# A change to a kernel

A Trainium2 kernel in Tile. Each change is traced through the code before it is run; then its result is given, and at the end why.

## The inputs

From the reference program:

~~~python
kernel_name = 'mk_conv_attn_hybrid_d2_conv_nchw128_12d5b2'
~~~

The reference program's inputs, by name, type and shape:

~~~text
x: float32 [4, 128, 64, 64]
L0_conv_ln_w: float32 [128]
L0_conv_ln_b: float32 [128]
L0_conv_lc_fc1_w: float32 [128, 1, 3, 3]
L0_conv_lc_fc1_b: float32 [128]
L0_conv_lc_ln_w: float32 [128]
L0_conv_lc_ln_b: float32 [128]
L0_conv_lc_fc2_w: float32 [128, 128]
L0_conv_lc_fc2_b: float32 [128]
L0_conv_in_proj_w: float32 [128, 32]
L0_conv_conv1d_w: float32 [64, 4]
L0_conv_conv1d_b: float32 [64]
L0_conv_x_proj_w: float32 [34, 64]
L0_conv_dt_proj_w: float32 [64, 2]
L0_conv_dt_proj_b: float32 [64]
L0_conv_A_log: float32 [64, 16]
L0_conv_D_skip: float32 [64]
L0_conv_out_proj_w: float32 [32, 64]
L0_conv_proj_w: float32 [128, 128]
L0_conv_proj_b: float32 [128]
L0_conv_skip_scale: float32 [1]
L1_attn_W_qkv: float32 [128, 384]
L1_attn_b_qkv: float32 [384]
L1_attn_W_proj: float32 [128, 128]
L1_attn_b_proj: float32 [128]
L1_ffn_router_w: float32 [128, 8]
L1_ffn_router_b: float32 [8]
L1_ffn_expert_w: float32 [8, 128, 128]
L1_ffn_expert_b: float32 [8, 128]
~~~

## The kernel

This version passes the check below. Parts that the changes do not touch are left out, as marked.

~~~python
from collections import deque
from contextlib import ExitStack
import concourse.bass as bass
import concourse.tile as tile
from concourse import mybir
from concourse.masks import make_identity
from concourse._compat import with_exitstack
F32 = mybir.dt.float32
F32R = mybir.dt.float32r
I32 = mybir.dt.int32
AF = mybir.ActivationFunctionType
ALU = mybir.AluOpType
AX = mybir.AxisListType
PSUM = bass.MemoryType.PSUM
P = 128
C = 128
EPS = 1e-5
BLK = 512
NT = BLK // P
IMG = 64
DI = 64
NST = 16
DH = 32
NH = 4
NE = 8
ATT_SCALE = 1.0 / (128.0**0.5)
SCORE_MAX = 50.0
VALUE_MAX = 1e12
@with_exitstack
def conv_mamba_attn_moe_kernel(ctx: ExitStack, tc: tile.TileContext, t: dict):
    nc = tc.nc
    x, out = t["x"], t["out"]
    B, _, L = x.shape
    NB = L // BLK
    NTILE = L // P
    ROWS = BLK // IMG
    const = ctx.enter_context(tc.tile_pool(name="const", bufs=1))
    small = ctx.enter_context(tc.tile_pool(name="small", bufs=4))
    dram = ctx.enter_context(tc.tile_pool(name="dram", bufs=2, space=bass.MemoryType.DRAM))
    tsave = dram.tile([B, P, NTILE * C], F32, name="tsave", bufs=1)
    setup = ExitStack()
    scratch = setup.enter_context(tc.tile_pool(name="scratch", bufs=1))
    def load(name, shape=None, src=None, eng=nc.sync, pool=const):
        src = t[name] if src is None else src
        w = pool.tile(list(shape or src.shape), F32, name=f"w_{name}")
        eng.dma_start(out=w, in_=src)
        return w
    ident = const.tile([P, P], F32, name="ident")
    make_identity(nc, ident)
    ones = const.tile([1, P], F32, name="ones")
    nc.gpsimd.memset(ones, 1.0)
    mhalf = const.tile([P, NT], F32, name="mhalf")
    nc.gpsimd.memset(mhalf, -0.5)
    rev = const.tile([P, NE], F32, name="rev")
# ... lines 55 to 69 left out
    taps = const.tile([P, 9, P], F32, name="taps")
    for k in range(9):
        nc.vector.tensor_scalar_mul(taps[:, k, :], ident, fc1w[:, k : k + 1])
    inxc = const.tile([P, 2, P], F32, name="inxc")
# ... lines 74 to 76 left out
    amat = const.tile([P, NST], F32, name="amat")
    nc.scalar.activation(amat, alog, AF.Exp)
    nc.vector.tensor_scalar_mul(amat, amat, -1.0)
    wdt = const.tile([P, P], F32, name="wdt")
    crow = const.tile([P, C], F32, name="crow")
    general = const.tile([1, 1], I32, name="general")
    with (
        tc.tile_pool(name="bound", bufs=1) as bd,
        tc.tile_pool(name="ps_w", bufs=2, space=PSUM) as ps_w,
    ):
        pw = ps_w.tile([P, P], F32, name="pw")
        nc.tensor.matmul(pw, lhsT=xdt, rhs=dtT, start=True, stop=True)
        nc.vector.tensor_copy(wdt, pw)
        pw = ps_w.tile([P, P], F32, name="pw")
        nc.tensor.matmul(pw[0:1, :], lhsT=bvc, rhs=wp, start=True, stop=True)
        crow1 = bd.tile([1, C], F32, name="crow1")
        nc.vector.tensor_add(crow1, pw[0:1, :], bp)
        pw = ps_w.tile([P, P], F32, name="pw")
        nc.tensor.matmul(pw, lhsT=ones, rhs=crow1, start=True, stop=True)
        nc.vector.tensor_copy(crow, pw)
        sq = bd.tile([P, 2 * NH + 1], F32, name="sq")
        nc.vector.memset(sq, 0.0)
        bsq = bd.tile([DH, 2 * NH], F32, name="bsq")
        for i, (w, bias) in enumerate(((wqn, bqn), (wkn, bkn))):
            for h in range(NH):
                r = slice(DH * h, DH * h + DH)
                pw = ps_w.tile([P, P], F32, name="pw")
                nc.tensor.matmul(pw[0:DH, 0:DH], lhsT=w[:, r], rhs=w[:, r], start=True, stop=True)
                g = bd.tile([DH, DH], F32, name="g", bufs=2)
                nc.vector.tensor_copy(g, pw[0:DH, 0:DH])
                pw = ps_w.tile([P, P], F32, name="pw")
# ... lines 108 to 110 left out
                k = NH * i + h
                nc.vector.tensor_reduce(sq[0:DH, k : k + 1], g, AX.X, ALU.add)
                nc.vector.tensor_copy(bsq[:, k : k + 1], bias[r, :])
        nc.vector.tensor_mul(bsq, bsq, bsq)
        g = bd.tile([P, C], F32, name="gv")
        nc.vector.tensor_mul(g, wv, wv)
        nc.vector.tensor_reduce(sq[:, 2 * NH : 2 * NH + 1], g, AX.X, ALU.add)
        col1 = bd.tile([P, 1], F32, name="col1")
        nc.vector.memset(col1, 1.0)
        pw = ps_w.tile([P, P], F32, name="pw")
        nc.tensor.matmul(pw[0:1, 0 : 2 * NH + 1], lhsT=col1, rhs=sq, start=True, stop=True)
        norm = bd.tile([1, 2 * NH + 1], F32, name="norm")
        nc.vector.tensor_copy(norm, pw[0:1, 0 : 2 * NH + 1])
        pw = ps_w.tile([P, P], F32, name="pw")
        nc.tensor.matmul(pw[0:1, 0 : 2 * NH], lhsT=col1[0:DH, :], rhs=bsq, start=True, stop=True)
        bnorm = bd.tile([1, 2 * NH], F32, name="bnorm")
        nc.vector.tensor_copy(bnorm, pw[0:1, 0 : 2 * NH])
        power = bd.tile([1, 4 * NH], F32, name="power")
        nc.gpsimd.memset(power[:, 0 : 2 * NH], 0.125)
        nc.gpsimd.memset(power[:, 2 * NH :], 0.5)
        wn = bd.tile([1, 2 * NH], F32, name="wn")
        nc.gpsimd.tensor_tensor(wn, norm[:, 0 : 2 * NH], power[:, 0 : 2 * NH], ALU.pow)
        nc.gpsimd.tensor_tensor(bnorm, bnorm, power[:, 2 * NH :], ALU.pow)
        most = bd.tile([1, 2 * NH], F32, name="most")
        nc.vector.scalar_tensor_tensor(most, wn, 1.001 * float(C) ** 0.5, bnorm, ALU.mult, ALU.add)
        score = bd.tile([1, NH], F32, name="score")
        nc.vector.tensor_mul(score, most[:, 0:NH], most[:, NH:])
        fine = bd.tile([1, NH + 1], F32, name="fine")
# ... lines 139 to 142 left out
        ok = bd.tile([1, 1], F32, name="ok")
        nc.vector.tensor_reduce(ok, fine, AX.X, ALU.min)
        nc.vector.tensor_scalar(ok, ok, -1.0, 1.0, ALU.mult, ALU.add)
        nc.vector.tensor_copy(general, ok)
    setup.close()
    def any_scores(whole, tok):
        wq, wk, bq, bk, bv, bp = (load(k, pool=whole) for k in ("wq", "wk", "bq", "bk", "bv", "bp"))
        def normalised(src, psum):
            st = small.tile([P, NT, 6], F32, name="st")
            mv = small.tile([P, NT, 2], F32, name="mv")
            for j in range(NT):
                nc.vector.bn_stats(out=st[:, j, :], in_=src[:, j, :])
            for j in range(NT):
                nc.vector.bn_aggr(out=mv[:, j, :], in_=st[:, j, :])
            rs = small.tile([P, NT], F32, name="rs")
            nc.gpsimd.tensor_scalar_add(rs, mv[:, :, 1], EPS)
            nc.gpsimd.tensor_tensor(rs, rs, mhalf, ALU.pow)
            xt = tok.tile([P, NT, C], F32, name="xt")
            for j in range(NT):
                nc.vector.tensor_scalar(
                    xt[:, j, :], src[:, j, :], mv[:, j, 0:1], rs[:, j : j + 1], ALU.subtract, ALU.mult
                )
            return transposed(xt, psum)
        def transposed(src, psum):
            ps = psum.tile([P, BLK], F32, tag="work", name="ps_t")
            for j in range(NT):
                nc.tensor.transpose(ps[:, j * P : (j + 1) * P], src[:, j, :], ident)
            return ps
        def summed(ps, terms):
            for i, (lhsT, rhs) in enumerate(terms):
                nc.tensor.matmul(ps, lhsT=lhsT, rhs=rhs, start=i == 0, stop=i == len(terms) - 1)
        def experts(o, t_tok, xf, lg):
            if True:
                with (
                    tc.tile_pool(name="moe", bufs=2) as moe,
                    tc.tile_pool(name="ps_ex", bufs=2, space=PSUM) as ps_ex,
                    tc.tile_pool(name="ps_moe", bufs=2, space=PSUM) as psum,
                ):
                    wide = [P, NTILE, NE]
                    def routed(name, last=NE):
                        return moe.tile([P, NTILE, last], F32, name=name, bufs=1)
# ... lines 184 to 187 left out
                    nc.scalar.activation(pr, pr, AF.Exp)
                    nc.vector.tensor_reduce(m, pr, AX.X, ALU.add)
                    nc.vector.reciprocal(m, m)
                    nc.vector.tensor_mul(pr, pr, m.to_broadcast(wide))
                    revb = rev[:, None, :].to_broadcast(wide)
                    def largest(src, tag):
                        top, f, pick = routed(f"top{tag}", 1), routed(f"f{tag}", 1), routed(f"pick{tag}")
                        nc.vector.tensor_reduce(top, src, AX.X, ALU.max)
                        nc.vector.tensor_tensor(pick, src, top.to_broadcast(wide), ALU.is_equal)
                        nc.vector.tensor_mul(pick, pick, revb)
                        nc.vector.tensor_reduce(f, pick, AX.X, ALU.max)
                        nc.vector.tensor_tensor(pick, pick, f.to_broadcast(wide), ALU.is_equal)
                        return top, pick
                    top1, pick1 = largest(pr, 1)
                    rest = routed("rest")
                    nc.vector.scalar_tensor_tensor(rest, pick1, -2.0, pr, ALU.mult, ALU.add)
                    top2, pick2 = largest(rest, 2)
                    nc.vector.tensor_add(pick1, pick1, pick2)
# ... lines 206 to 210 left out
                    for i in range(NB):
                        for j in range(NT):
                            k = NT * i + j
                            ex = ps_ex.tile([P, NE, C], F32, name="ex")
# ... lines 215 to 222 left out
                            for e in range(NE):
                                nc.vector.scalar_tensor_tensor(
                                    acc, ex[:, e, :], pr[:, k, e : e + 1], acc, ALU.mult, ALU.add
                                )
                        ps = psum.tile([P, BLK], F32, tag="work", name="ps_p")
# ... lines 228 to 231 left out
                        prT = moe.tile([NE, BLK], F32, name="prT")
                        nc.scalar.copy(prT, ps[0:NE, :])
                        ps = psum.tile([P, BLK], F32, tag="work", name="ps_f")
# ... lines 235 to 240 left out
                        res = moe.tile([P, BLK], F32, name="res")
                        nc.scalar.copy(res, ps)
                        nc.sync.dma_start(out=o[:, i * BLK : (i + 1) * BLK], in_=res)
        def layer1_any(o, t_tok, xa):
            with ExitStack() as es:
                att = es.enter_context(tc.tile_pool(name="att", bufs=1))
                qT = [att.tile([P, L], F32, name=f"qT{hp}") for hp in range(2)]
                kT = [att.tile([P, L], F32, name=f"kT{hp}") for hp in range(2)]
                v = att.tile([P, NTILE, NH, 2 * DH], F32, name="v")
                nc.gpsimd.memset(v[:, :, :, DH:], 1.0)
                lg = att.tile([P, NTILE, NE], F32, name="lg")
                with tc.tile_pool(name="ps_qkv", bufs=4, space=PSUM) as psum:
                    for i in range(NB):
                        s = slice(i * BLK, (i + 1) * BLK)
                        for hp in range(2):
                            for dst, w, bias in ((qT, wq, bq), (kT, wk, bk)):
                                ps = psum.tile([P, BLK], F32, tag="work", name="ps_qk")
# ... lines 258 to 261 left out
                        ps = psum.tile([P, NT, NH, DH], F32, tag="work", name="ps_v")
# ... lines 263 to 268 left out
                xf = whole.tile([P, L], F32, tag="xcm", name="xf")
                with (
                    tc.tile_pool(name="sm", bufs=2) as sm,
                    tc.tile_pool(name="ps_sc", bufs=3, space=PSUM) as ps_sc,
                    tc.tile_pool(name="ps_av", bufs=1, space=PSUM) as ps_av,
                    tc.tile_pool(name="ps_att", bufs=1, space=PSUM) as psum,
                ):
                    def row_max(qb):
                        mx = sm.tile([P, NH, NT, NB], F32, name="mx")
                        for hp in range(2):
                            for j in range(NT):
                                k = NT * qb + j
                                for kb in range(NB):
                                    sc = ps_sc.tile([P, 2, BLK], F32, tag="sc", name="sc1")
# ... lines 283 to 293 left out
                        neg = sm.tile([P, NH, NT], F32, name="neg")
                        nc.vector.tensor_reduce(neg, mx, AX.X, ALU.max, negate=True)
                        for h in range(NH):
                            r = 64 * (h % 2) + DH
                            ps = psum.tile([P, BLK], F32, tag="work", name="ps_m")
# ... lines 299 to 306 left out
                    def attended(qb, sums):
                        s = slice(qb * BLK, (qb + 1) * BLK)
                        for hp in range(2):
                            av = ps_av.tile([P, BLK], F32, name="av")
                            for k in range(NTILE):
                                sc = ps_sc.tile([P, 2, BLK], F32, tag="sc", name="sc2")
# ... lines 313 to 318 left out
                                pT = sm.tile([P, 2, BLK], F32, name="pT")
# ... lines 320 to 326 left out
                            avs = sm.tile([P, BLK], F32, name=f"avs{hp}")
                            nc.scalar.copy(avs, av)
                            sums.append(avs)
                    def closed(qb, sums):
                        ao = tok.tile([P, NT, NH, DH], F32, name="ao", bufs=1)
                        for j in range(NT):
                            ps = psum.tile([P, NH, 2 * DH], F32, tag="work", name="ps_a")
# ... lines 334 to 338 left out
                            rden = small.tile([P, NH, 1], F32, name="rden")
# ... lines 340 to 343 left out
                        aT = sm.tile([P, BLK], F32, name="aT", bufs=1)
                        nc.scalar.copy(aT, transposed(ao.rearrange("p j h d -> p j (h d)"), psum))
                        ps = psum.tile([P, NT, C], F32, tag="work", name="ps_o")
# ... lines 347 to 351 left out
                        ps = psum.tile([P, NT, NE], F32, tag="work", name="ps_r")
# ... lines 353 to 364 left out
                    for qb in range(NB):
                        ahead = row_max(qb + 1) if qb + 1 < NB else iter(())
                        sums = []
                        for _ in attended(qb, sums):
                            next(ahead, None)
                        for _ in ahead:
                            pass
                        closed(qb, sums)
                experts(o, t_tok, xf, lg)
        return layer1_any, normalised
    last = {}
    def queued(ins):
        e = ins.ins.engine
        if e in last:
            tc.add_manual_dep(
                ins.ins, last[e],
                mybir.DependencyInfo(mybir.DependencyClass.NoSync, mybir.DependencyReason.DATA),
                reason="order",
            )
        last[e] = ins.ins.name
        return ins
    class Queue:
        def __init__(self, engine):
            self.engine = engine
        def __getattr__(self, name):
            op = getattr(self.engine, name)
            return lambda *args, **kw: queued(op(*args, **kw))
    tensor, vector, scalar, gpsimd, sync = (
        Queue(e) for e in (nc.tensor, nc.vector, nc.scalar, nc.gpsimd, nc.sync)
    )
    def mm(out, lhsT, rhs, start=True, stop=True):
        tensor.matmul(out, lhsT=lhsT, rhs=rhs, start=start, stop=stop)
    def summed(ps, terms):
        for i, (lhsT, rhs) in enumerate(terms):
            mm(ps, lhsT, rhs, i == 0, i == len(terms) - 1)
    outgoing = []
    def send(out, in_, slots=1):
        outgoing.append([slots, out, in_])
    def flush():
        for entry in outgoing:
            entry[0] -= 1
            if entry[0] == 0:
                sync.dma_start(out=entry[1], in_=entry[2])
        outgoing[:] = [entry for entry in outgoing if entry[0]]
    main = ExitStack()
    def pool(name, bufs=1, space=None):
        return main.enter_context(
            tc.tile_pool(name=name, bufs=bufs, **({} if space is None else {"space": space}))
        )
    mix, att, side = pool("mix"), pool("att"), pool("side")
    ps_sc, ps_av, ps_y = pool("ps_sc", 2, PSUM), pool("ps_av", 1, PSUM), pool("ps_y", 1, PSUM)
    ps_work = pool("ps_work", 1, PSUM)
    def work(lane, shape=None):
        return ps_work.tile(shape or [P, BLK], F32, tag=f"work{lane}", name=f"ps_{lane}")
    def tmp(lane, name, shape=None):
        return side.tile(shape or [P, BLK], F32, tag=f"tmp{lane}", name=name, bufs=4)
    def transposed(lane, src):
        ps = work(lane)
        for j in range(NT):
            tensor.transpose(ps[:, j * P : (j + 1) * P], src[:, j, :], ident)
        return ps
    def by_tile(src):
        return src.rearrange("p (j c) -> p j c", c=P)
    def normalised(lane, src):
        st = small.tile([P, NT, 6], F32, name=f"st{lane}")
        mv = small.tile([P, NT, 2], F32, name=f"mv{lane}")
        for j in range(NT):
            vector.bn_stats(out=st[:, j, :], in_=src[:, j, :])
        for j in range(NT):
            vector.bn_aggr(out=mv[:, j, :], in_=st[:, j, :])
        rs = small.tile([P, NT], F32, name=f"rs{lane}")
        gpsimd.tensor_scalar_add(rs, mv[:, :, 1], EPS)
        gpsimd.tensor_tensor(rs, rs, mhalf, ALU.pow)
        shift = small.tile([P, NT], F32, name=f"shift{lane}")
        gpsimd.tensor_mul(shift, mv[:, :, 0], rs)
        gpsimd.tensor_scalar_mul(shift, shift, -1.0)
        yield
        yield
        xt = tmp(lane, "xt", [P, NT, C])
        for j in range(NT):
            scalar.activation(
                xt[:, j, :], src[:, j, :], AF.Identity, bias=shift[:, j : j + 1],
                scale=rs[:, j : j + 1],
            )
        yield
        return xt
    group_of, y0_of, xn_of, pairs_of, in_of, gated, kqv = {}, {}, {}, {}, {}, {}, {}
    IMAGE = "p (r w) -> p r w"
    def load_x(src, i, name):
        xs = side.tile([P, BLK], F32, tag="xs", name=name, bufs=4)
        sync.dma_start(out=xs, in_=src[:, i * BLK : (i + 1) * BLK])
        return xs
    def group_norm(b):
        gst = small.tile([P, NB, 6], F32, name="gst", bufs=1)
        ahead = [load_x(x[b], i, "xg") for i in range(2)]
        yield
        yield
        for i in range(0, NB, 2):
            now = ahead
            if i + 2 < NB:
                ahead = [load_x(x[b], i + 2 + u, "xg") for u in range(2)]
            yield
            for u in range(2):
                vector.bn_stats(out=gst[:, i + u, :], in_=now[u])
            yield
        gmv = small.tile([P, 2], F32, name="gmv", bufs=1)
        vector.bn_aggr(out=gmv, in_=gst)
        ps = work("Y")
        mm(ps[:, 0:1], gmat, gmv[:, 0:1])
        yield
        gm = small.tile([P, 1], F32, name="gm", bufs=2)
        vector.tensor_copy(gm, ps[:, 0:1])
        gd = small.tile([P, 1], F32, name="gd", bufs=1)
        vector.tensor_sub(gd, gmv[:, 0:1], gm)
        gv = small.tile([P, 1], F32, name="gv", bufs=1)
        vector.scalar_tensor_tensor(gv, gd, gd, gmv[:, 1:2], ALU.mult, ALU.add)
        yield
        ps = work("Y")
        mm(ps[:, 0:1], gmat, gv)
        yield
        gr = small.tile([P, 1], F32, name="gr", bufs=2)
        vector.tensor_scalar_add(gr, ps[:, 0:1], EPS)
        gpsimd.tensor_tensor(gr, gr, mhalf[:, 0:1], ALU.pow)
        group_of[b] = gm, gr
        yield
    def first_norm(b, i, lane):
        gn = load_x(x[b], i, "gn")
        yield
        gm, gr = group_of[b]
        yield
        yield
        vector.tensor_scalar(gn, gn, gm, gr, ALU.subtract, ALU.mult)
        yield
        ps = transposed(lane, by_tile(gn))
        yield
        xt = yield from normalised(lane, by_tile(ps))
        ps = transposed(lane, xt).rearrange(IMAGE, w=IMG)
        yield
        y0 = mix.tile([P, ROWS + 2, IMG + 2], F32, name="y0", bufs=4)
        gpsimd.memset(y0[:, :, 0:1], 0.0)
        gpsimd.memset(y0[:, :, IMG + 1 : IMG + 2], 0.0)
        inner = slice(1, 1 + IMG)
        scalar.activation(y0[:, 1 : 1 + ROWS, inner], ps, AF.Identity, bias=lnb, scale=lnw)
        if i == 0:
            gpsimd.memset(y0[:, 0, inner], 0.0)
        else:
            above = y0_of[b, i - 1]
            scalar.activation(
                above[:, ROWS + 1, inner], ps[:, 0, :], AF.Identity, bias=lnb, scale=lnw
            )
            gpsimd.tensor_copy(y0[:, 0, inner], above[:, ROWS, inner])
        if i == NB - 1:
            gpsimd.memset(y0[:, ROWS + 1, inner], 0.0)
        y0_of[b, i] = y0
        yield
    def y0_rows(b, i, dr=1, dc=1):
        return y0_of[b, i][:, dr : dr + ROWS, dc : dc + IMG]
    def conv(b, i):
        cm = tmp("Y", "cm")
        h = work("Y") if b == 0 else cm
        hr = h.rearrange(IMAGE, w=IMG)
        def tap(k):
            y0 = y0_rows(b, i, k // 3, k % 3)
            w = fc1w[:, k : k + 1]
            if b == 0:
                mm(hr, taps[:, k, :], y0, k == 0, k == 8)
            elif k == 0:
                vector.tensor_scalar(hr, y0, w, fc1b, ALU.mult, ALU.add)
            else:
                vector.scalar_tensor_tensor(hr, y0, w, hr, ALU.mult, ALU.add)
        for k in range(0, 9, 2):
            if b:
                yield
            tap(k)
            if k < 8:
                tap(k + 1)
            if b == 0:
                yield
                if k == 8:
                    scalar.activation(cm, h, AF.Identity, bias=fc1b)
            yield
        ps = transposed("Y", by_tile(cm))
        yield
        xt = yield from normalised("Y", by_tile(ps))
        ps = transposed("Y", xt)
        yield
        g = tmp("Y", "g")
        scalar.activation(g, ps, AF.Gelu, bias=lcb, scale=lcw)
        yield
        ps = work("Y")
        mm(ps, fc2T, g)
        yield
        cm = tmp("Y", "cm")
        vector.scalar_tensor_tensor(
            cm.rearrange(IMAGE, w=IMG), ps.rearrange(IMAGE, w=IMG), fc2b, y0_rows(b, i),
            ALU.add, ALU.add,
        )
        yield
        ps = transposed("Y", by_tile(cm))
        yield
        xt = yield from normalised("Y", by_tile(ps))
        ps = transposed("Y", xt)
        yield
        xn = mix.tile([P, 3 + BLK], F32, name="xn", bufs=3)
        scalar.activation(xn[:, 3:], ps, AF.Identity, bias=lnb, scale=lnw)
        if i == 0:
            gpsimd.memset(xn[:, 0:3], 0.0)
        else:
            gpsimd.tensor_copy(xn[:, 0:3], xn_of[b, i - 1][:, BLK : BLK + 3])
        xn_of[b, i] = xn
        pairs = mix.tile([P, 2, 2 + BLK], F32, name="pairs")
        for p in range(2):
            for late in range(2):
                send(
                    pairs[DI * late : DI * late + DI, p, :],
                    xn[DI * p : DI * p + DI, late : late + 2 + BLK],
                )
        pairs_of[b, i] = pairs
        yield
        yield
        yield
    def inputs(b, i, p):
        xn, pairs = xn_of[b, i], pairs_of[b, i]
        r = slice(DI * p, DI * p + DI)
        ps = work("Y")
        summed(ps, [(inxc[:, j, :], pairs[:, p, 2 * j : 2 * j + BLK]) for j in range(2)])
        pz = work("X")
        mm(pz, inz[r, :], xn[r, 3 : 3 + BLK])
        yield
        xin = mix.tile([P, BLK], F32, name="xin", bufs=2)
        scalar.activation(xin, ps, AF.Silu, bias=cb)
        zs = mix.tile([P, BLK], F32, name="zs", bufs=4)
        scalar.activation(zs, pz, AF.Silu)
        yield
        pb = work("X")
        mm(pb[0:DI, :], wbc, xin)
        ps = work("Y")
        mm(ps, wdt, xin)
        yield
        bc = tmp("Y", "bc")[0:DI, :]
        scalar.copy(bc, pb[0:DI, :])
        bcd = dram.tile([2, NST, 2 * BLK], F32, name="bcd", bufs=4)
        send(bcd.rearrange("c n (k q) -> (c n k) q", k=2), bc, 2)
        e = tmp("Y", "e")
        scalar.activation(e, ps, AF.Abs, bias=dtb)
        scalar.activation(e, e, AF.Exp, scale=-1.0)
        ln = tmp("Y", "ln")
        scalar.activation(ln, e, AF.Ln, bias=1.0)
        delta = mix.tile([P, BLK], F32, name="delta", bufs=2)
        scalar.activation(delta, ps, AF.Relu, bias=dtb)
        yield
        yield
        du = mix.tile([P, BLK], F32, name="du", bufs=2)
        lost = du
        gpsimd.tensor_scalar(lost, e, 1.0, -1.0, ALU.add, ALU.add)
        gpsimd.tensor_sub(lost, e, lost)
        gpsimd.tensor_add(ln, ln, lost)
        gpsimd.tensor_add(delta, delta, ln)
        gpsimd.tensor_mul(du, delta, xin)
        in_of[b, i, p] = xin, zs, delta, du, bcd
        yield
        yield
        yield
    states = [mix.tile([P, 2, NST], F32, name=f"state{k}") for k in range(2)]
    def fetched(b, i, p, n):
        bcd = in_of[b, i, p][4]
        w = mix.tile([P, 2, BLK], F32, name="rows", bufs=4)
        sync.dma_start(
            out=w.rearrange("p k q -> p (k q)"),
            in_=bcd[:, n, :][None].to_broadcast([DI, 2, 2 * BLK]),
        )
        return w
    def decayed(b, i, p, n):
        da = mix.tile([P, BLK], F32, name="da", bufs=2)
        scalar.activation(da, in_of[b, i, p][2], AF.Exp, scale=amat[:, n : n + 1])
        return da
    def scan(b, i, p, n, w, da):
        du = in_of[b, i, p][3]
        h = mix.tile([P, BLK], F32, name="h", bufs=3)
        vector.tensor_mul(h, w[:, 0, :], du)
        vector.tensor_tensor_scan(
            out=h, data0=da, data1=h, initial=0.0 if i == 0 else states[b % 2][:, p, n : n + 1],
            op0=ALU.mult, op1=ALU.add,
        )
        hc = mix.tile([P, BLK], F32, name="hc", bufs=5)
        vector.tensor_mul(hc, w[:, 1, :], h)
        return h, hc
    def scanned(b, i, p, y):
        xin, zs, delta, du, bcd = in_of.pop((b, i, p))
        vector.scalar_tensor_tensor(xin, xin, dsk, y, ALU.mult, ALU.add)
        gpsimd.tensor_mul(zs, xin, zs)
        gated[b, i, p] = zs
    vst = side.tile([P, NH, NT, 2 * DH], F32, name="vst")
    gpsimd.memset(vst[:, :, :, DH:], 1.0)
    def closed(b, i):
        if i == 0:
            kqv[b] = [], [], [], dram.tile([P, NTILE * C], F32, name="td")
        kd, qd, vd, td = kqv[b]
        j, u = divmod(i, 2)
        if u == 0:
            kd.append(dram.tile([P, 2, 2 * BLK], F32, name=f"kd{j}"))
            qd.append(dram.tile([P, 2, 2, 2 * BLK], F32, name=f"qd{j}"))
            vd.append(dram.tile([NH, 2, P, NT * 2 * DH], F32, name=f"vd{j}"))
        kd, qd, vd, sj = kd[j], qd[j], vd[j], slice(u * BLK, (u + 1) * BLK)
        s = slice(i * BLK, (i + 1) * BLK)
        cm = tmp("X", "cm")
        vector.scalar_tensor_tensor(
            cm.rearrange(IMAGE, w=IMG), xn_of[b, i][:, 3:].rearrange(IMAGE, w=IMG), skip,
            y0_rows(b, i), ALU.mult, ALU.add,
        )
        xr = load_x(t["xtok"][b], i, "xr")
        yield
        yield
        ps = work("X")
        for p in range(2):
            r = slice(DI * p, DI * p + DI)
            mm(ps[r, :], wout[:, p, r], gated.pop((b, i, p)))
        yield
        vector.tensor_add(cm, ps, cm)
        gpsimd.tensor_add(by_tile(xr), by_tile(xr), projb[:, None, :].to_broadcast([P, NT, C]))
        yield
        ps = transposed("X", by_tile(cm))
        yield
        xt = yield from normalised("X", by_tile(ps))
        ps = transposed("X", xt)
        yield
        f = tmp("X", "f")
        scalar.activation(f, ps, AF.Identity, bias=lnb, scale=lnw)
        yield
        ps = work("X", [P, NT, C])
        for j in range(NT):
            mm(ps[:, j, :], f[:, j * P : (j + 1) * P], projT)
        yield
        tt = side.tile([P, NT, C], F32, name="tt")
        vector.tensor_add(tt, ps, by_tile(xr))
        send(tsave[b][:, s], tt.rearrange("p j c -> p (j c)"), 2)
        xt = yield from normalised("X", tt)
        tr = tmp("X", "tr", [P, NT, C])
        gpsimd.tensor_add(tr, tt, crow[:, None, :].to_broadcast([P, NT, C]))
        send(td[:, s], tr.rearrange("p j c -> p (j c)"), 2)
        ps = transposed("X", xt)
        yield
        xa = tmp("X", "xa")
        scalar.copy(xa, ps)
        yield
        for d, w, bias in ((kd, wkn, bkn), (qd, wqn, bqn)):
            ps = work("X")
            mm(ps, w, xa)
            yield
            hi = side.tile([P, BLK], F32R, name="hi", bufs=2)
            scalar.activation(hi, ps, AF.Identity, bias=bias)
            lo = side.tile([P, BLK], F32R, name="lo", bufs=2)
            vector.scalar_tensor_tensor(
                lo, ps, bias, hi.bitcast(F32), ALU.add, ALU.subtract
            )
            for half, w in enumerate((hi, lo)):
                w = w.bitcast(F32)
                if len(d.shape) == 4:
                    send(d[:, :, half, sj], w[:, None, :].to_broadcast([P, 2, BLK]))
                else:
                    send(d[:, half, sj], w)
            yield
        ps = work("X", [P, NT, NH, DH])
        for j in range(NT):
            mm(ps[:, j].rearrange("p h d -> p (h d)"), xa[:, j * P : (j + 1) * P], wv)
        yield
        vector.tensor_copy(vst[:, :, :, 0:DH], ps.rearrange("p j h d -> p h j d"))
        send(vd[:, u].rearrange("h p q -> p h q"), vst.rearrange("p h j d -> p h (j d)"))
        yield
        yield
        yield
    STEP, PART = 2, 8
    def queries(b, qp, h):
        qs = att.tile([P, 2 * BLK], F32R, name="qs", bufs=2)
        src = kqv[b][1][qp][DH * h : DH * h + DH].rearrange("d a r l -> (d a r) l")
        sync.dma_start(out=qs.bitcast(F32), in_=src)
        return qs
    def keys(b, h, k):
        ks = att.tile([P, PART * P], F32R, name="ks", bufs=3)
        src = kqv[b][0][k][DH * h : DH * h + DH].rearrange("d a l -> (d a) l")
        sync.dma_start(
            out=ks.bitcast(F32), in_=src[:, None, :].to_broadcast([2 * DH, 2, PART * P])
        )
        return ks
    def values(b, h, k):
        v = att.tile([P, PART // NT, NT, 2 * DH], F32, name="v", bufs=3)
        sync.dma_start(
            out=v.rearrange("p i j d -> p i (j d)"),
            in_=kqv[b][2][k][h].rearrange("i p q -> p i q"),
        )
        return v
    RUNS = (
        (0, (0, 1)), (1, (0, 1)), (2, (0, 1, 2)), (0, (2,)), (0, (3,)), (1, (2, 3)), (2, (3,)),
        (3, (0, 1, 2, 3)),
    )
    def quarters_ready(b, *quarters):
        return all(("closed", b, 2 * j + 1) in done for j in quarters)
    def attention(b):
        seen, parts = [], []
        for q, ks in RUNS:
            final = sum(len(k) for p, k in seen if p == q) + len(ks) == NB // 2
            for h in range(NH):
                for k in ks:
                    parts.append((q, h, k, k == ks[0], k == ks[-1], any(p == q for p, _ in seen), final))
            seen.append((q, ks))
        def load(part, qs=None):
            q, h, k, first, _, more, _ = part
            prev = None
            if qs is None:
                qs = queries(b, q, h)
            if first and more:
                prev = att.tile([P, BLK], F32, name="prev", bufs=2)
                sync.dma_start(out=prev, in_=partial.pop((b, q, h)))
            return qs, keys(b, h, k), values(b, h, k), prev
        ahead = None
        for at, part in enumerate(parts):
            q, h, k, first, last, _, final = part
            if ahead is None:
                while not quarters_ready(b, q, k):
                    yield None
                ahead = load(part)
# ... lines 786 to 791 left out
            for g in range(0, PART, STEP):
                if g >= STEP and ahead is None and at + 1 < len(parts):
                    nxt = parts[at + 1]
                    if quarters_ready(b, nxt[0], nxt[2]):
                        ahead = load(nxt, qs if nxt[:2] == (q, h) and not nxt[3] else None)
                pTs = []
                for j in range(g, g + STEP):
                    sc = ps_sc.tile([P, 2, BLK], F32, name="sc")
# ... lines 800 to 804 left out
                    pT = att.tile([P, 2, BLK], F32, name="pT", bufs=4)
                    scalar.activation(pT, sc, AF.Exp, scale=ATT_SCALE)
                    pTs.append((v[:, j // NT, j % NT, :], pT))
                yield (
                    b, q, h, pTs, first and g == 0, last and g + STEP == PART, prev, final,
                )
    sums, partial, total, inverse, later = [None], {}, {}, {}, deque()
    def weighted(group):
        b, q, h, pTs, first, last, prev, final = group
        if first:
            sums[0] = ps_av.tile([P, BLK], F32, name="av")
        av = sums[0]
        for k, (v, pT) in enumerate(pTs):
            for u in range(2):
                mm(
                    av[64 * u : 64 * u + 2 * DH, :], v, pT[:, u, :],
                    first and k == 0, last and k == STEP - 1,
                )
        if last:
            avs = att.tile([P, BLK], F32, name="avs", bufs=2)
# ... lines 825 to 827 left out
            if not final:
                partial[b, q, h] = dram.tile([P, BLK], F32, name=f"avd{q}{h}")
                send(partial[b, q, h], avs, 3)
                return
            if h == 0:
                total[b, q] = dram.tile([2, 2, NH, DH, BLK], F32, name=f"total{q}")
# ... lines 834 to 838 left out
    def inverted(b, q):
        den = small.tile([P, 2 * NH * BLK // P], F32, name="den", bufs=1)
# ... lines 841 to 848 left out
        inverse[b, q] = d = dram.tile([2, NH, BLK], F32, name="inverse")
        send(d.rearrange("u h (a n) -> (u h a) n", n=n), den)
        yield
        for u in range(2):
            lanes["X"].append((
                ("out", b, 2 * q + u), lambda lane, i=2 * q + u: finished(b, i, lane), [],
            ))
        yield
    def finished(b, qb, lane):
# ... lines 858 to 860 left out
        acc = side.tile([P, NT, C], F32, name="acc", bufs=2)
# ... lines 862 to 887 left out
        def routed(name, n=NE):
            return small.tile([P, NT, n], F32, name=f"{name}{lane}", bufs=1)
# ... lines 890 to 901 left out
        def largest(src, tag):
            top, f, pick = routed(f"top{tag}", 1), routed(f"f{tag}", 1), routed(f"pick{tag}")
            vector.tensor_reduce(top, src, AX.X, ALU.max)
            vector.tensor_tensor(pick, src, top.to_broadcast(wide), ALU.is_equal)
            vector.tensor_mul(pick, pick, revb)
            vector.tensor_reduce(f, pick, AX.X, ALU.max)
            vector.tensor_tensor(pick, pick, f.to_broadcast(wide), ALU.is_equal)
            return top, pick
        top1, pick1 = largest(pr, 1)
        rest = routed("rest")
        vector.scalar_tensor_tensor(rest, pick1, -2.0, pr, ALU.mult, ALU.add)
        top2, pick2 = largest(rest, 2)
        vector.tensor_add(pick1, pick1, pick2)
# ... lines 915 to 925 left out
        shares = dram.tile([NE, BLK], F32, name=f"shares{lane}")
        send(shares, prT)
        yield
        def share(e):
            if lane == "X":
                w = side.tile([P, 2, BLK], F32, name="share", bufs=3)
            else:
                w = mix.tile([P, 2, BLK], F32, tag="rows", name="share", bufs=4)
            sync.dma_start(
                out=w.rearrange("p k q -> p (k q)"),
                in_=shares[e : e + 2].rearrange("e q -> (e q)")[None].to_broadcast([P, 2 * BLK]),
            )
            return w
        ps = work(lane)
        mm(ps, eb8, prT, True, False)
        for j in range(NT):
            mm(ps[:, j * P : (j + 1) * P], acc[:, j, :], ident, False, j == NT - 1)
        yield
        res = tmp(lane, "res")
        scalar.copy(res, ps)
        yield
        ahead = deque(share(e) for e in (0, 2))
        yield
        yield
        for e in range(0, NE, 2):
            if e + 4 < NE:
                ahead.append(share(e + 4))
            yield
            w = ahead.popleft()
            if e:
                vector.tensor_add(res, res, ps)
            vector.tensor_mul(w, w, xf[:, None, :].to_broadcast([P, 2, BLK]))
            yield
            ps = work(lane)
            for u in range(2):
                mm(ps, ew[:, e + u, :], w[:, u, :], u == 0, u == 1)
        yield
        vector.tensor_add(res, res, ps)
        send(out[b][:, s], res, 2)
        yield
        yield
        yield
    lanes, done, running = {"X": deque(), "Y": deque()}, set(), {}
    inside = {"X": False, "Y": False}
    def advance(lane, second):
        if inside[lane] != second:
            return False
        while True:
            if lane not in running:
                tasks = lanes[lane] if lanes[lane] or slot < len(units) else lanes["X"]
                if not tasks or not all(k in done for k in tasks[0][2]):
                    return False
                key, stages, _ = tasks.popleft()
                running[lane] = key, stages(lane) if callable(stages) else stages
            key, stages = running[lane]
            try:
                next(stages)
                inside[lane] = not second
                return True
            except StopIteration:
                assert not second
                done.add(key)
                del running[lane]
    def until(key):
        while key not in done:
            flush()
            count = len(done)
            moved = [
                advance(*half) for half in (("X", True), ("Y", False), ("Y", True), ("X", False))
            ]
            assert any(moved) or len(done) > count, key
    blocks = [(b, i) for b in range(B) for i in range(NB)]
    def before(k, n):
        return [("closed", *blocks[k - n])] if k >= n else []
    X, Y = lanes["X"], lanes["Y"]
    X.append((("y0", *blocks[1]), first_norm(*blocks[1], "X"), [("y0", *blocks[0])]))
    for k in range(-2, len(blocks)):
        if 0 <= k:
            b, i = blocks[k]
            Y.append((("in", b, i, 1), inputs(b, i, 1), [("scan", *blocks[k - 1], 1)] if k else []))
        if k + 2 < len(blocks):
            b, i = blocks[k + 2]
            if i == 0:
                Y.append((("group", b), group_norm(b), []))
            if k + 2 != 1:
                Y.append((("y0", b, i), first_norm(b, i, "Y"), before(k + 2, 4)))
        if 0 <= k + 1 < len(blocks):
            b, i = blocks[k + 1]
            below = [("y0", b, i + 1)] if i < NB - 1 else []
            Y.append((("xn", b, i), conv(b, i), before(k + 1, 3) + below))
            Y.append((
                ("in", b, i, 0), inputs(b, i, 0),
                before(k + 1, 2) + ([("scan", *blocks[k], 0)] if k >= 0 else []),
            ))
    left = [None]
    def attention_groups():
        for b in range(B):
            yield from attention(b)
        left.clear()
    groups = attention_groups()
    units = [(b, i, p, n) for b, i in blocks for p in range(2) for n in range(NST)]
    ALONE = NB // 2 * 2 * NST
    rows, decays, old, due = {}, {}, None, deque()
    even, y_of, waiting, slot = None, {}, None, 0
    while slot < len(units) or due or waiting or left or later or lanes["X"] or running:
        flush()
        for ahead in range(slot if slot == 0 else slot + 3, min(slot + 4, len(units))):
            until(("in", *units[ahead][:3]))
            rows[ahead] = fetched(*units[ahead])
        if old:
            (b, i, p, n), h = old
            if i < NB - 1:
                scalar.copy(states[b % 2][:, p, n : n + 1], h[:, BLK - 1 : BLK])
            old = None
        for ahead in range(slot if slot == 0 else slot + 1, min(slot + 2, len(units))):
            decays[ahead] = decayed(*units[ahead])
        group = next(groups, None)
        if slot < len(units):
            unit = units[slot]
            h, hc = scan(*unit, rows.pop(slot), decays.pop(slot))
            old = unit, h
            b, i, p, n = unit
            if slot < ALONE:
                due.append((slot + 1, unit, hc, n == 0))
            elif n % 2 == 0:
                even = hc
            else:
                gpsimd.tensor_add(even, even, hc)
                due.append((slot + 2, unit, even, n == 1))
        advance("X", True)
        advance("Y", False)
        while due and due[0][0] <= slot:
            _, unit, term, first = due.popleft()
            b, i, p, n = unit
            if first:
                y_of[b, i, p] = ps_y.tile([P, BLK], F32, name="y")
            mm(y_of[b, i, p], ident, term, first, n == NST - 1)
            if n == NST - 1:
                scanned(b, i, p, y_of.pop((b, i, p)))
                done.add(("scan", b, i, p))
                if p == 1:
                    lanes["X"].appendleft((("closed", b, i), closed(b, i), []))
        advance("Y", True)
        if waiting:
            weighted(waiting)
        waiting = group
        advance("X", False)
        while later and later[0][0] <= slot:
            next(later.popleft()[1])
        slot += 1
    while outgoing:
        flush()
    main.close()
    with tc.If(nc.values_load(general[0:1, 0:1]) > 0):
        again = ExitStack()
        whole = again.enter_context(tc.tile_pool(name="whole", bufs=1))
        tok = again.enter_context(tc.tile_pool(name="tok", bufs=2))
        layer1_any, anew = any_scores(whole, tok)
        with tc.For_i(0, B, 1) as b:
            t_tok = whole.tile([P, NTILE, C], F32, name="t_tok")
            xa = whole.tile([P, L], F32, tag="xcm", name="xa")
            nc.sync.dma_start(
                out=t_tok.rearrange("p k c -> p (k c)"),
                in_=tsave[bass.ds(b, 1)].rearrange("o p q -> (o p) q"),
            )
            with tc.tile_pool(name="ps_again", bufs=4, space=PSUM) as psum:
                for i in range(NB):
                    ps = anew(t_tok[:, NT * i : NT * (i + 1), :], psum)
# ... lines 1094 to 1096 left out
def _laid_out(i):
    import numpy as np
    f = {k: np.asarray(a) for k, a in i.items()}
    c0 = {k[len("L0_conv_") :]: a for k, a in f.items() if k.startswith("L0_conv_")}
    def col(a):
        return a.reshape(-1, 1)
    def row(a):
        return a.reshape(1, -1)
    def twice(a):
        return np.repeat(a, 2, axis=0)
# ... lines 1107 to 1155 left out
def kernel(**inputs):
# ... lines 1157 to 1160 left out
    t = {
        k: nc.dram_tensor(f"in_{k}", a.shape, mybir.dt.from_np(a.dtype), kind="ExternalInput").ap()
        for k, a in laid.items()
    }
    t["out"] = nc.dram_tensor("out", laid["x"].shape, F32, kind="ExternalOutput").ap()
# ... lines 1166 to 1170 left out
~~~

## The check

Each version is built for the chip and then run in the instruction-level simulator with its race detector on. The run must end, and the outputs must be finite and agree with the reference within bounds. A version can fail by a data race, a semaphore race, a deadlock, NaN or inf, wrong values, a read of memory that it has not written, or a refusal by the build. The simulator fills memory that was never written with NaN and refuses most reads of bytes that still belong to an earlier tile. Tile gives a tile its slot at its first write; tiles of one tag take their slots in the order in which the code first writes them, while other ready work may be reordered; a deadlock over slots is found when the kernel is built.

## Change 1, to the kernel above

~~~diff
--- before.py
+++ after.py
@@ -448,6 +448,7 @@
             )
         yield
         return xt
+    held = set()
     group_of, y0_of, xn_of, pairs_of, in_of, gated, kqv = {}, {}, {}, {}, {}, {}, {}
     IMAGE = "p (r w) -> p r w"
     def load_x(src, i, name):
@@ -586,6 +587,10 @@
     def inputs(b, i, p):
         xn, pairs = xn_of[b, i], pairs_of[b, i]
         r = slice(DI * p, DI * p + DI)
+        while held:
+            yield
+            yield
+        held.add("in")
         ps = work("Y")
         summed(ps, [(inxc[:, j, :], pairs[:, p, 2 * j : 2 * j + BLK]) for j in range(2)])
         pz = work("X")
@@ -601,6 +606,7 @@
         ps = work("Y")
         mm(ps, wdt, xin)
         yield
+        held.clear()
         bc = tmp("Y", "bc")[0:DI, :]
         scalar.copy(bc, pb[0:DI, :])
         bcd = dram.tile([2, NST, 2 * BLK], F32, name="bcd", bufs=4)
@@ -679,13 +685,19 @@
         for p in range(2):
             r = slice(DI * p, DI * p + DI)
             mm(ps[r, :], wout[:, p, r], gated.pop((b, i, p)))
+        done.add(("freed", b, i))
         yield
         vector.tensor_add(cm, ps, cm)
         gpsimd.tensor_add(by_tile(xr), by_tile(xr), projb[:, None, :].to_broadcast([P, NT, C]))
         yield
+        while held:
+            yield
+            yield
+        held.add("closed")
         ps = transposed("X", by_tile(cm))
         yield
         xt = yield from normalised("X", by_tile(ps))
+        held.clear()
         ps = transposed("X", xt)
         yield
         f = tmp("X", "f")
@@ -996,8 +1008,14 @@
             assert any(moved) or len(done) > count, key
     blocks = [(b, i) for b in range(B) for i in range(NB)]
     def before(k, n):
-        return [("closed", *blocks[k - n])] if k >= n else []
+        return [("freed", *blocks[k - n])] if k >= n else []
     X, Y = lanes["X"], lanes["Y"]
+    def upper(k):
+        b, i = blocks[k]
+        if i == 0:
+            Y.append((("group", b), group_norm(b), []))
+        if k != 1:
+            Y.append((("y0", b, i), first_norm(b, i, "Y"), before(k, 4)))
     X.append((("y0", *blocks[1]), first_norm(*blocks[1], "X"), [("y0", *blocks[0])]))
     for k in range(-2, len(blocks)):
         if 0 <= k:
@@ -1005,10 +1023,8 @@
             Y.append((("in", b, i, 1), inputs(b, i, 1), [("scan", *blocks[k - 1], 1)] if k else []))
         if k + 2 < len(blocks):
             b, i = blocks[k + 2]
-            if i == 0:
-                Y.append((("group", b), group_norm(b), []))
-            if k + 2 != 1:
-                Y.append((("y0", b, i), first_norm(b, i, "Y"), before(k + 2, 4)))
+            if k + 2 == 0 or i > 0:
+                upper(k + 2)
         if 0 <= k + 1 < len(blocks):
             b, i = blocks[k + 1]
             below = [("y0", b, i + 1)] if i < NB - 1 else []
@@ -1017,6 +1033,8 @@
                 ("in", b, i, 0), inputs(b, i, 0),
                 before(k + 1, 2) + ([("scan", *blocks[k], 0)] if k >= 0 else []),
             ))
+        if 0 < k + 2 < len(blocks) and blocks[k + 2][1] == 0:
+            upper(k + 2)
     left = [None]
     def attention_groups():
         for b in range(B):
~~~

### Trace

1. The diff, hunk by hunk.
 - A Python set `held` is added; it touches no memory.
 - `inputs`: a wait loop `while held: yield; yield`, then `held.add("in")` before `work("Y")` and `work("X")` (PSUM tags workY, workX, one slot each).
 - `inputs`: `held.clear()` after the yield that follows the wdt product.
 - `closed`: `done.add(("freed", b, i))` after the wout matmuls; a wait loop and `held.add("closed")` before `transposed("X", by_tile(cm))`; a clear after `normalised`.
 - `before` names "freed" instead of "closed". It gates y0 (4 slots), xn (3), zs (4).
 - `upper(k)` collects group_norm and first_norm. For a block with i == 0 other than block 0, both are queued after `conv` and `inputs(…, 0)`.

2. Parity of halves. `advance` runs a lane only when `inside[lane] == second`, and a task may end only with `assert not second`. So every task starts in a first half (F) and needs an even yield count. `inputs` has 8 yields: after pz, silu, pb, two after delta, three after du. Each trip of the wait loop adds two, so the count stays even. In `closed` the loop stands after four yields (two after `load_x`, one after wout, one after the adds), so it is met in F and left in F. Its remaining yields are unchanged, and the assertion holds.

3. What does workX need? One slot is shared by lane X and by `inputs` in lane Y. A slot's order is X second half (T), Y F, Y T, X F. A lane X tile written at X F of slot s and read at X T of s+1 lies wholly outside Y F to Y T. A tile that lives longer does not: `ps` under `normalised` is written at F(s), read by bn_stats at T(s+1), and read by `scalar.activation` at T(s+2). It spans Y F and Y T of s+1. If pz were first written there, its matmul would wait for a scalar instruction chained behind `scalar.activation(zs, pz, AF.Silu)`: a cycle. This is the place the lock concerns.

4. Does the lock cover both sides? `inputs` at Y F(s) adds; pz is read at Y T(s); pb is written at Y F(s+1). At Y T(s+1) the clear runs, and `scalar.copy(bc, pb[0:DI, :])` follows with no yield between. Clearing before the read is harmless, since lane X cannot be traced until that half returns. X F(s+1) then finds `held` empty.
 Other side: `closed` adds at X F(s), and T(s+2) emits the activation. The next resume is X F(s+2), which clears and writes the next transposed tile, read at X T(s+3) before Y F(s+3). `inputs` was refused at Y F(s+1) and Y F(s+2). The intervals are disjoint.

5. Can the lock hang the Python loop? Only one `inputs` runs at a time (lane Y is serial) and only one `closed`. The holder has no wait of its own between add and clear. A waiting generator still yields, so `assert any(moved)` in `until` is met. First real trip, near slot 193: scan(5,1) is done in the due loop and closed(5) starts at X F(193). in(6,1) starts at Y F(194) and clears at Y T(195); closed reaches its loop at X F(195) and enters without waiting.

6. Is "freed" early enough to be wrong? Before it, `closed` has traced the read of `xn_of[b, i][:, 3:]` and `y0_rows(b, i)` into cm, and both matmuls with `gated.pop((b, i, p))`. After it, the body names xr, cm, f, tt, tr, xa, hi, lo and vst among others, and none of y0, xn or zs.
 - y0: block k takes the slot of k-4, whose last reader is that cm instruction; the copy from `above` and the conv taps are older.
 - xn: conv(k) takes the slot of k-3, with `xn_of[b, i - 1]` read by conv(k-2) and its sends flushed long before.
 - zs: two per block, four slots; the new Silu for block k+1 comes after the matmul reads of block k-1 are traced.
 The new first writes wait on accessors already traced, so no cycle forms. Attention still tests `("closed", b, 2 * j + 1)`, added only at StopIteration after the sends and three yields, so kd, qd and vd are written in trace order before their reads.

7. Reordered tasks, blocks 6 to 9 with NB = 8. At k=6 the queue gets in(6,1), conv(7), in(7,0), group(1), y0(8). At k=7: in(7,1), y0(9), conv(8), in(8,0). Does anything read y0(8) before it exists? conv(7) has i = NB-1, so `below` is empty and row ROWS+1 was zeroed by first_norm. y0(8) has i == 0 and never touches `above`. conv(8) waits on y0(9), queued ahead of it. `group_of[1]` is written before first_norm(8) in the same lane. For k+2 = 0 the first branch calls `upper(0)` and the second needs 0 < k+2; for k+2 = 1, i > 0 calls `upper(1)`, where `k != 1` suppresses the duplicate. No block is lost or doubled.

8. Tag xs has 4 slots. group_norm keeps now (2) and ahead (2), and xr may be a fifth. `xr` can live longer if closed waits. The fifth DMA then needs the bn_stats traced in the next half, whose tiles are already loaded, so a release exists without xr. Moreover group(1) now follows in(7,0), gated by scan(6,0) near slot 209, while closed(6) starts near 225 and closed(5) is over unless lane X lags. No forced cycle is found. gn and xr together need two slots.

9. Other long holders: `normalised("X", tt)` reads SBUF, not workX. tmpX (4 slots) keeps cm longer only while closed itself stands still. Sends count down at `flush` and are only given more time. No new engine operand is introduced, so legality and space are unchanged.

10. Left out: part of `finished`, `weighted`, `inverted` and `attention`. Whether `finished` in lane X keeps workX over a Y pair cannot be read. It takes no lock, and the task timing against `inputs` shifts a little, which leaves a residual risk.

11. Weighing. The riskiest new access is the earlier reuse of y0, xn and zs behind "freed", closed by the mm with `gated.pop((b, i, p))` and the cm instruction before `done.add`. The workX sharing is closed by `held` at both ends. What remains is a slot deadlock through unseen lines or a changed lane alignment. The forecast is a pass.

Verdict before the run: it passes the check (chance of passing: 82 in 100).

### Result

The version passed the check. It also gave the right result on a Trainium2 chip.

## Why change 1 passed

A near version deadlocked:

~~~text
DeadlockException: Deadlock detected!
Tile ps_X_6504 (needed by I-6505, InstMatmult from kernel.py::391) is waiting for a slot of tag 'workX' of pool 'ps_work' (bufs=1); all of that tag's slots are held by ps_X_6464.
If the tiles on a line above must be live at the same time, raise bufs= for their tag or give some of them another tag.
  line 1173, in kernel: with tile.TileContext(nc) as tc:
~~~

From that version to this one:

~~~diff
--- before.py
+++ after.py
@@ -449,4 +449,5 @@
         yield
         return xt
+    held = set()
     group_of, y0_of, xn_of, pairs_of, in_of, gated, kqv = {}, {}, {}, {}, {}, {}, {}
     IMAGE = "p (r w) -> p r w"
@@ -587,4 +588,8 @@
         xn, pairs = xn_of[b, i], pairs_of[b, i]
         r = slice(DI * p, DI * p + DI)
+        while held:
+            yield
+            yield
+        held.add("in")
         ps = work("Y")
         summed(ps, [(inxc[:, j, :], pairs[:, p, 2 * j : 2 * j + BLK]) for j in range(2)])
@@ -602,4 +607,5 @@
         mm(ps, wdt, xin)
         yield
+        held.clear()
         bc = tmp("Y", "bc")[0:DI, :]
         scalar.copy(bc, pb[0:DI, :])
@@ -685,7 +691,12 @@
         gpsimd.tensor_add(by_tile(xr), by_tile(xr), projb[:, None, :].to_broadcast([P, NT, C]))
         yield
+        while held:
+            yield
+            yield
+        held.add("closed")
         ps = transposed("X", by_tile(cm))
         yield
         xt = yield from normalised("X", by_tile(ps))
+        held.clear()
         ps = transposed("X", xt)
         yield
~~~

The risky place is the single `workX` slot, shared by lane X and `inputs` in lane Y. In `closed`, the `ps` from `transposed("X", by_tile(cm))` is written in an X first half. It is read by `bn_stats` one slot later and by `scalar.activation` two slots later, so a Y pair of halves falls inside its life. If `inputs` traces `pz = work("X")` there, `scalar.activation(zs, pz, AF.Silu)` is chained by `queued` ahead of that activation. The matmul needs the slot, the slot needs the activation, and the activation needs the Silu.

`while held:` with `held.add` and `held.clear()` at both ends keeps the two intervals apart. Each refused trip takes two yields, so the half parity stays.

The near version has the "freed" gate and the reordered queue but lacks only the `held` lines. Its message says ps_X_6504 waits for `workX` (bufs=1), held by ps_X_6464. The names do not say which is which; likely 6464 is the tile under `normalised` and 6504 is `pz` or `pb`. The kernel before the change had the same two uses; likely its "closed" gate and queue order kept them from coinciding.

The rule comes from the code's order edges and the message.

The trace in hindsight. Step 3 with step 4 decided it: the cycle through the Silu and the disjoint intervals are recounted and hold. The 8 yields of `inputs` and the 4 before the loop in `closed` are right.

Step 5 is false in "First real trip, near slot 193". The first `closed` is for block 0: its last unit is slot 31, due at 32. The value 193 is correct for block 5 (191 + 2), and the relative timing is the same at both, so the conclusion stands. That trip shows no collision; the near version's deadlock shows others occur.

Steps 8 and 10 left doubts over `xs` slots and the omitted body of `finished`; the pass settles that no slot deadlock arises there in this build.

To carry over. When a task gate is loosened or tasks are reordered across lanes that share a one-slot PSUM tag, find each tile that lives across the other lane's halves. Check that an exclusion spans it from before its first write until its last read is traced, given fixed per-engine order.
